# Ordering of the centred-token scratch buffer between chunks in the FFN layer norm of a hand-synchronised macaron (MoE, scan attention, MoE) kernel

A Trainium2 kernel in raw Bass, reviewed for correctness before it was run.

## The reference

~~~python
import numpy as np
import jax
import jax.numpy as jnp
def _softmax(x, axis=-1):
    return jax.nn.softmax(x, axis=axis)
def _gelu(x):
    return jax.nn.gelu(x, approximate=True)
def _silu(x):
    return jax.nn.silu(x)
def _sigmoid(x):
    return jax.nn.sigmoid(x)
def _layernorm(x, axis=-1, eps=1e-05):
    m = jnp.mean(x, axis=axis, keepdims=True)
    v = jnp.var(x, axis=axis, keepdims=True)
    return (x - m) / jnp.sqrt(v + eps)
def _scatter_add(tgt, idx, src, axis=0):
    return tgt.at[idx].add(src)
def _segment_sum(src, seg, n):
    return jax.ops.segment_sum(src, seg, n)
kernel_name = 'mk_macaron_d1_jaxref_r8_1eaaf5'
def setup_inputs(seed: int=0):
    np.random.seed(seed)
    _w = jnp.asarray
    def _L0_attn_setup():
        import jax, jax.numpy as jnp
        import numpy as np
        key = jax.random.key(seed)
        ks = jax.random.split(key, 5)
        Bsz, T, d = (8, 256, 128)
        x = jax.random.normal(ks[0], (Bsz, T, d), dtype=jnp.float32)
        W_in = jax.random.normal(ks[1], (d, d), dtype=jnp.float32) * (1.0 / np.sqrt(d))
        b_in = jnp.zeros((d,), dtype=jnp.float32)
        log_A = -jnp.ones((d,), dtype=jnp.float32)
        B_vec = jax.random.normal(ks[2], (d,), dtype=jnp.float32) * 0.05
        C = jax.random.normal(ks[3], (d, d), dtype=jnp.float32) * 0.05
        D = jnp.zeros((d,), dtype=jnp.float32)
        return {'x': x, 'W_in': W_in, 'b_in': b_in, 'log_A': log_A, 'B_vec': B_vec, 'C': C, 'D': D}
    _L0_attn_in = _L0_attn_setup()
    def _L0_ffn_setup():
        import jax, jax.numpy as jnp
        import numpy as np
        NUM_EXPERTS = 8
        EXPERT_CAPACITY = 2.0
        key = jax.random.key(seed)
        k1, k2, k3, k4 = jax.random.split(key, 4)
        B, T, C, H, E = (4, 512, 128, 512, NUM_EXPERTS)
        x = jax.random.normal(k1, (B, T, C), jnp.float32)
        gate_w = jax.random.normal(k2, (C, E), jnp.float32) * 0.02
        w1 = jax.random.normal(k3, (E, C, H), jnp.float32) * 0.02
        w2 = jax.random.normal(k4, (E, H, C), jnp.float32) * 0.02
        return {'x': x, 'gate_w': gate_w, 'w1': w1, 'w2': w2}
    _L0_ffn_in = _L0_ffn_setup()
    _d = {'L0_attn_x': _L0_attn_in['x'], 'L0_attn_W_in': _L0_attn_in['W_in'], 'L0_attn_b_in': _L0_attn_in['b_in'], 'L0_attn_log_A': _L0_attn_in['log_A'], 'L0_attn_B_vec': _L0_attn_in['B_vec'], 'L0_attn_C': _L0_attn_in['C'], 'L0_attn_D': _L0_attn_in['D'], 'L0_ffn_gate_w': _L0_ffn_in['gate_w'], 'L0_ffn_w1': _L0_ffn_in['w1'], 'L0_ffn_w2': _L0_ffn_in['w2']}
    _x0 = _d['L0_attn_x']
    _d['L0_attn_x'] = jax.random.normal(jax.random.fold_in(jax.random.key(seed), 1), (16, 256, 128), dtype=_x0.dtype)
    del _x0
    return _d
def reference(L0_attn_x, L0_attn_W_in, L0_attn_b_in, L0_attn_log_A, L0_attn_B_vec, L0_attn_C, L0_attn_D, L0_ffn_gate_w, L0_ffn_w1, L0_ffn_w2):
    def _L0_attn_ref(x, W_in, b_in, log_A, B_vec, C, D):
        import jax, jax.numpy as jnp
        import numpy as np
        u = jnp.einsum('btd,de->bte', x, W_in) + b_in
        A = -jnp.exp(log_A)
        b = u * B_vec
        a = jnp.broadcast_to(A, b.shape)
        def combine(e1, e2):
            a1, b1 = e1
            a2, b2 = e2
            return (a1 * a2, b1 * a2 + b2)
        _, h_seq = jax.lax.associative_scan(combine, (a, b), axis=1)
        y = jnp.einsum('bts,sd->btd', h_seq, C)
        return y + x * D
    def _L0_ffn_ref(x, gate_w, w1, w2):
        import jax, jax.numpy as jnp
        import numpy as np
        NUM_EXPERTS = 8
        EXPERT_CAPACITY = 2.0
        B, T, C = x.shape
        E = gate_w.shape[1]
        cap = int(EXPERT_CAPACITY * T / E)
        scores = jnp.einsum('BTC,CE->BTE', x, gate_w)
        probs = jax.nn.softmax(scores, axis=-1)
        probs_et = jnp.transpose(probs, (0, 2, 1))
        top_p, top_idx = jax.lax.top_k(probs_et, cap)
        xin = jnp.take_along_axis(x[:, None, :, :], top_idx[..., None], axis=2)
        h = jax.nn.gelu(jnp.einsum('BElC,ECH->BElH', xin, w1), approximate=False)
        y = jnp.einsum('BElH,EHC->BElC', h, w2)
        y = y * top_p[..., None]
        b_idx = jnp.arange(B)[:, None, None]
        out = jnp.zeros((B, T, C), x.dtype).at[b_idx, top_idx].add(y)
        return out
    x = L0_attn_x
    x = x + 0.5 * _L0_ffn_ref(_layernorm(x, axis=-1), L0_ffn_gate_w, L0_ffn_w1, L0_ffn_w2)
    x = x + _L0_attn_ref(_layernorm(x, axis=-1), L0_attn_W_in, L0_attn_b_in, L0_attn_log_A, L0_attn_B_vec, L0_attn_C, L0_attn_D)
    x = x + 0.5 * _L0_ffn_ref(_layernorm(x, axis=-1), L0_ffn_gate_w, L0_ffn_w1, L0_ffn_w2)
    return x
_drawn_inputs = setup_inputs
def setup_inputs(seed=0):
    import zlib
    import numpy as np
    out = dict(_drawn_inputs(seed))
    spreads = {'L0_attn_b_in': (0.0, 2.0), 'L0_attn_log_A': (-1.0, 0.6), 'L0_attn_D': (0.0, 0.1)}
    factors = {'L0_ffn_gate_w': 5.288, 'L0_ffn_w1': 4.719, 'L0_ffn_w2': 4.641}
    for name, (base, spread) in spreads.items():
        noise = np.random.default_rng([zlib.crc32(name.encode()), seed]).standard_normal(out[name].shape)
        drawn = base * np.exp(spread * noise) if base else spread * noise
        out[name] = jnp.asarray(drawn.astype(out[name].dtype))
    for name, factor in factors.items():
        out[name] = (out[name] * factor).astype(out[name].dtype)
    return out
~~~

## The kernel before

This version failed with a data race:

~~~text
RaceCondition: Single-core race (core 0)
WRITE(zf) without proper synchronization with prior op READ(zf) which is DVE instruction #17, but this WRITE is only synchronized with DVE instructions through #16.
Prior Instruction I-1012 : DVE TensorScalarPtr out=[dt.float16@xn_set:R[DVE_tmp_1010][[4096, 128], [1, 512]]] in=[dt.float32@zf_set:[[512, 128], [1, 512]], 1024, dt.float16@xn_set:R[DVE_tmp_1000][[4096, 128], [1, 512]]] op0=AluOpType.mult reverse0=False op1=AluOpType.subtract reverse1=False apply_transpose=False is_tensor_scalar_addr=False is_scalar_tensor_tensor=True is_tensor_tensor_scan=False negate_second_output=False  update:S[xn_ready]++1
Current Instruction I-956 : DVE TensorScalarPtr out=[dt.float32@zf_set:[[512, 128], [1, 512]]] in=[dt.float32@x_set:R[DVE_tmp_963][[4096, 128], [1, 512]], 1] op0=AluOpType.mult reverse0=False op1=AluOpType.bypass reverse1=False apply_transpose=False is_tensor_scalar_addr=False is_scalar_tensor_tensor=False is_tensor_tensor_scan=False negate_second_output=False  update:S[dve_chain]++1
~~~

~~~python
import numpy as np
from contextlib import ExitStack, contextmanager
import concourse.bass as bass
from concourse import mybir
FP32 = mybir.dt.float32
FP16 = mybir.dt.float16
INT32 = mybir.dt.int32
UINT32 = mybir.dt.uint32
ALU = mybir.AluOpType
ACT = mybir.ActivationFunctionType
AX = mybir.AxisListType
class Chain:
    def __init__(self, eng, sem):
        self.eng, self.sem = eng, sem
        self.base, self.local, self.offset = 0, 0, 0
    def link(self, instruction):
        instruction.then_inc(self.sem, 1)
        self.local += 1
        self.eng.wait_ge(self.sem, self.offset + self.base + self.local)
    @contextmanager
    def loop(self, start, end, links):
        self.base, self.local = self.base + self.local, 0
        with self.eng.Fori(start, end) as i:
            self.offset = i * links
            self.base -= start * links
            yield i
            assert self.local == links, (self.local, links)
            self.base += start * links
        self.base, self.local, self.offset = self.base + (end - start) * links, 0, 0
def macaron_kernel(nc, x_d, w_in_d, b_in_d, log_a_d, b_vec_d, c_d, d_d, gate_d, w1_d, w2_d, out_d):
    B, T, C = x_d.shape
    E, _, H = w1_d.shape
    P = 128
    TH = T // P
    CAP = 2 * T // E
    HB = B // 2
    NPH = 4
    NCH = 4
    CB = HB // NCH
    CT = CB * TH
    HT = HB * TH
    PAIRS = E // 2
    HC = H // P
    UNITS = 2 * PAIRS * 2
    SLOTS = HB * CAP
    ROUNDS = CAP // 8
    assert C == P and SLOTS == 512 and 2 * CAP == P and HC == 4 and NCH == PAIRS
    EPS = 1e-5
    LN_SCALE = 2.0 ** 10
    W_TOP = 2.0 ** 13
    Y_SCALE = 2.0 ** -23
    EXP_BITS = 0x7F800000
    ctx = ExitStack()
    with ctx:
        def sb(name, shape, dt=FP32):
            return ctx.enter_context(nc.sbuf_tensor(name, shape, dt))
        def sem(name):
            return ctx.enter_context(nc.semaphore(name))
        x = sb("x", [P, B * TH, C])
        w1f = sb("w1f", [P, E, H])
        w2f = sb("w2f", [P, E, HC, C])
        w1s = sb("w1s", [P, 2, E, H], FP16)
        w2s = sb("w2s", [P, 2, E, HC, C], FP16)
        gwf = sb("gwf", [P, E])
        gws = sb("gws", [P, 2, E], FP16)
        w_in = sb("w_in", [P, P])
        c_mat = sb("c_mat", [P, P])
        d_row = sb("d_row", [P, C])
        b_in = sb("b_in", [P, 1])
        b_vec = sb("b_vec", [P, 1])
        log_a = sb("log_a", [P, 1])
        exp_a = sb("exp_a", [P, 1])
        decay = sb("decay", [P, T])
        ident = sb("ident", [P, P])
        ident16 = sb("ident16", [P, P], FP16)
        iota = sb("iota", [P, T], FP16)
        half_neg = sb("half_neg", [P, CT])
        amax = sb("amax", [P, 4])
        amax_all = sb("amax_all", [P, 4])
        pow2 = sb("pow2", [P, 4])
        scale = sb("scale", [P, 4])
        gelu_scale = sb("gelu_scale", [P, 1])
        h_scale = sb("h_scale", [P, 1])
        exp_scale = sb("exp_scale", [P, 1])
        out_scale = sb("out_scale", [P, 1])
        mean = sb("mean", [P, CT])
        squares = sb("squares", [P, CT, C])
        var_eps = sb("var_eps", [P, CT])
        rstd = sb("rstd", [P, CT])
        mean_a = sb("mean_a", [P, CT])
        var_eps_a = sb("var_eps_a", [P, CT])
        rstd_a = sb("rstd_a", [P, CT])
        zf = sb("zf", [P, CT, C])
        xn = sb("xn", [P, 2, HT, C], FP16)
        xt = sb("xt", [P, CT, 2, P], FP16)
        za = sb("za", [P, CT, C])
        zd = sb("zd", [P, CT, C])
        zt = sb("zt", [P, CT * P])
        bt = sb("bt", [P, CT * P])
        hseq = sb("hseq", [P, CT * P])
        smax = sb("smax", [P, HT])
        sdiff = sb("sdiff", [P, HT, E])
        sexp = sb("sexp", [P, HT, E])
        ssum = sb("ssum", [P, HT])
        srec = sb("srec", [P, HT])
        probs = sb("probs", [P, HT, E])
        RW = HB * E
        ranked = sb("ranked", [RW, 2, T])
        top = sb("top", [RW, CAP])
        idx = sb("idx", [RW, CAP], UINT32)
        top2 = sb("top2", [RW, 2, CAP])
        idx2 = sb("idx2", [RW, 2, CAP])
        idx_s = sb("idx_s", [P, PAIRS, HB])
        top_s = sb("top_s", [P, PAIRS, HB])
        onehot = sb("onehot", [P, HB, PAIRS, T], FP16)
        onehot_t = sb("onehot_t", [P, 2, TH, PAIRS * P], FP16)
        xin = sb("xin", [P, 2, E, HB, CAP], FP16)
        hf = sb("hf", [P, 2, 2 * SLOTS])
        hs = sb("hs", [P, 4, 2, 2 * SLOTS], FP16)
        yt = sb("yt", [P, HB, 2, CAP])
        yf = sb("yf", [P, 2, 4, C])
        ys = sb("ys", [P, 2, HB, PAIRS, C], FP16)
        ps = ctx.enter_context(nc.psum_tensor("ps", [P, 8, 512], FP32))
        Y_BANK, TY_BANK, SIDE_BANK, SCORE_BANK = 4, 5, 6, 7
        side = ps[:, SIDE_BANK, :]
        side16 = side.bitcast(FP16).rearrange("p (t s c) -> p t s c", t=CT, s=2)
        score = ps[:, SCORE_BANK, 0:HT * E].rearrange("p (h b e) -> p h b e", h=TH, e=E)
        x_in = [sem(f"x_in{h}") for h in range(2)]
        gate_in, w1_in, w2_in, att_in = sem("gate_in"), sem("w1_in"), sem("w2_in"), sem("att_in")
        consts = sem("consts")
        amax_ready, amax_shared = sem("amax_ready"), sem("amax_shared")
        scales_ready, w_high, w_split = sem("scales_ready"), sem("w_high"), sem("w_split")
        gate_high, gate_split = sem("gate_high"), sem("gate_split")
        loga_exp, decay_ready = sem("loga_exp"), sem("decay_ready")
        dve_chain, act_chain, pool_chain = sem("dve_chain"), sem("act_chain"), sem("pool_chain")
        ln_var, ln_rstd, xn_ready = sem("ln_var"), sem("ln_rstd"), sem("xn_ready")
        xt_ready, xt_copied, scored = sem("xt_ready"), sem("xt_copied"), sem("scored")
        sdiff_ready, sexp_ready, probs_ready = sem("sdiff_ready"), sem("sexp_ready"), sem("probs_ready")
        pt_turned, topk_ready, topk_turned = sem("pt_turned"), sem("topk_ready"), sem("topk_turned")
        onehot_ready, turned, turned_copied = sem("onehot_ready"), sem("turned"), sem("turned_copied")
        gathered, high_copied, low_copied = sem("gathered"), sem("high_copied"), sem("low_copied")
        up_done, gelu_done, h_high, h_low = sem("up_done"), sem("gelu_done"), sem("h_high"), sem("h_low")
        down_done, y_copied = sem("down_done"), sem("y_copied")
        y_turned, y_weighed, y_split = sem("y_turned"), sem("y_weighed"), sem("y_split")
        scattered, x_updated = sem("scattered"), sem("x_updated")
        att_var, att_rstd, z_ready, xd_added = sem("att_var"), sem("att_rstd"), sem("z_ready"), sem("xd_added")
        zt_ready, zt_copied, u_ready = sem("zt_ready"), sem("zt_copied"), sem("u_ready")
        hseq_ready, v_ready, v_added = sem("hseq_ready"), sem("v_ready"), sem("v_added")
        out_sent = sem("out_sent")
        CREDIT = 2
        def tiles_of(half, i):
            return bass.ds(half * HT + i * CT, CT) if not isinstance(i, int) else slice(half * HT + i * CT, half * HT + (i + 1) * CT)
        def at(i, n):
            return bass.ds(i, n) if not isinstance(i, int) else slice(i, i + n)
        block = ctx.enter_context(nc.Block())
        @block.sync
        def _(sp):
            xv = x_d.rearrange("b (h p) c -> p (b h) c", p=P)
            ov = out_d.rearrange("b (h p) c -> p (b h) c", p=P)
            q = HT // 2
            for k in range(2):
                sp.dma_start(x[:, k * q:(k + 1) * q, :], xv[:, k * q:(k + 1) * q, :]).then_inc(x_in[0], 16)
            sp.dma_start(gwf[:, :], gate_d).then_inc(gate_in, 16)
            sp.dma_start(w1f[:, :, :], w1_d.rearrange("e c h -> c e h")).then_inc(w1_in, 16)
            sp.dma_start(w2f[:, :, :, :], w2_d.rearrange("e (k p) c -> p e k c", p=P)).then_inc(w2_in, 16)
            sp.dma_start(x[:, HT:2 * HT, :], xv[:, HT:2 * HT, :]).then_inc(x_in[1], 16)
            sp.dma_start(w_in[:, :], w_in_d).then_inc(att_in, 16)
            sp.dma_start(c_mat[:, :], c_d).then_inc(att_in, 16)
            sp.dma_start(d_row[:, :], d_d.rearrange("(a c) -> a c", a=1).broadcast_to([P, C])).then_inc(att_in, 16)
            for dst, src in ((b_in, b_in_d), (b_vec, b_vec_d), (log_a, log_a_d)):
                sp.dma_start(dst[:, :], src.rearrange("(c a) -> c a", a=1)).then_inc(att_in, 16)
            for half in range(2):
                for k in range(2):
                    lo = half * HT + k * q
                    sp.wait_ge(x_updated, CREDIT + (2 + half) * HB + (k + 1) * HB // 2)
                    sp.dma_start(ov[:, lo:lo + q, :], x[:, lo:lo + q, :]).then_inc(out_sent, 16)
            sp.wait_ge(out_sent, 4 * 16)
        @block.gpsimd
        def _(pool):
            chain = Chain(pool, pool_chain)
            chain.link(nc.gpsimd.memset(ident[:, :], 0.0))
            chain.link(nc.gpsimd.affine_select(out=ident[:, :], in_=ident[:, :], compare_op=ALU.not_equal,
                                               fill=1.0, base=0, pattern=[[-1, P]], channel_multiplier=1))
            nc.gpsimd.tensor_copy(ident16[:, :], ident[:, :]).then_inc(consts, 1)
            nc.gpsimd.memset(half_neg[:, :], -0.5).then_inc(consts, 1)
            nc.gpsimd.iota(iota[:, :], pattern=[[1, T]], base=0, channel_multiplier=0,
                           allow_small_or_imprecise_dtypes=True).then_inc(consts, 1)
            pool.wait_ge(consts, 3)
            def ffn_rstd(c):
                pool.wait_ge(ln_var, c + 1)
                nc.gpsimd.tensor_tensor(rstd[:, :], var_eps[:, :], half_neg[:, :], ALU.pow).then_inc(ln_rstd, 1)
            def att_rstd_pool(a):
                pool.wait_ge(att_var, a + 1)
                nc.gpsimd.tensor_tensor(rstd_a[:, :], var_eps_a[:, :], half_neg[:, :], ALU.pow).then_inc(att_rstd, 1)
            def att_skip(a, half, i):
                pool.wait_ge(z_ready, a + 1)
                tiles = tiles_of(half, i)
                chain.link(nc.gpsimd.tensor_tensor(zd[:, :, :], za[:, :, :],
                                                   d_row[:, :].unsqueeze(1).broadcast_to([P, CT, C]), ALU.mult))
                nc.gpsimd.tensor_tensor(x[:, tiles, :], x[:, tiles, :], zd[:, :, :], ALU.add).then_inc(xd_added, 1)
            def y_parts(p, i):
                for g in range(2):
                    n = (p * PAIRS + i) * 2 + g
                    pool.wait_ge(y_weighed, 1 + n + 1)
                    hi, lo = (ys[:, part, 4 * g:4 * g + 4, at(i, 1), :] for part in range(2))
                    src = yf[:, g, :, :].unsqueeze(2)
                    chain.link(nc.gpsimd.tensor_copy(hi, src))
                    nc.gpsimd.tensor_tensor(lo, src, hi, ALU.subtract).then_inc(y_split, 1)
            pool.nop().then_inc(y_split, CREDIT)
            pool.wait_ge(amax_ready, 1)
            nc.gpsimd.partition_all_reduce(amax_all[:, 2:3], amax[:, 2:3], P, bass.bass_isa.ReduceOp.max).then_inc(amax_shared, 1)
            with pool.Fori(0, NCH) as i:
                ffn_rstd(i)
            pool.wait_ge(amax_ready, 2)
            nc.gpsimd.partition_all_reduce(amax_all[:, 0:2], amax[:, 0:2], P, bass.bass_isa.ReduceOp.max).then_inc(amax_shared, 1)
            pool.wait_ge(att_in, 6 * 16)
            for p in range(NPH):
                with chain.loop(0, PAIRS, 2) as i:
                    y_parts(p, i)
                if 0 < p < 3:
                    with chain.loop(0, NCH, 1) as i:
                        att_rstd_pool((p - 1) * NCH + i)
                        att_skip((p - 1) * NCH + i, p - 1, i)
                        ffn_rstd((p + 1) * NCH + i)
                elif p == 0:
                    with pool.Fori(0, NCH) as i:
                        ffn_rstd((p + 1) * NCH + i)
        @block.scalar
        def _(act):
            chain = Chain(act, act_chain)
            def xt_copy(c):
                act.wait_ge(xt_ready, c + 1)
                nc.scalar.copy(xt[:, :, :, :], side16).then_inc(xt_copied, 1)
            def zt_copy(a):
                act.wait_ge(zt_ready, a + 1)
                nc.scalar.copy(zt[:, :], side).then_inc(zt_copied, 1)
            def softmax_exp(ph):
                act.wait_ge(sdiff_ready, ph + 1)
                nc.scalar.activation(sexp[:, :, :], sdiff[:, :, :], ACT.Exp, scale=exp_scale[:, :]).then_inc(sexp_ready, 1)
            def turned_copy(p, b, k):
                act.wait_ge(turned, p * HB + b + 1)
                if not (p == 0 and isinstance(b, int) and b < 2):
                    act.wait_ge(gathered, p * HB + b - 1)
                nc.scalar.copy(onehot_t[:, k, :, :].rearrange("p h s -> p (h s)"),
                               ps[:, Y_BANK + k, :].bitcast(FP16)).then_inc(turned_copied, 1)
            def high_copy(p, b, k):
                act.wait_ge(gathered, p * HB + b + 1)
                nc.scalar.copy(xin[:, 0, :, at(b, 1), :],
                               ps[:, 2 * k, :].rearrange("p (e o s) -> p e o s", e=E, o=1)).then_inc(high_copied, 1)
            def gelu(p, i, u):
                n = p * UNITS + i * 4 + u
                act.wait_ge(up_done, n + 1)
                act.wait_ge(h_low, n + 1)
                nc.scalar.activation(hf[:, u % 2, :], ps[:, 2 * (u % 2):2 * (u % 2) + 2, :].rearrange("p a b -> p (a b)"),
                                     ACT.Gelu, scale=gelu_scale[:, :]).then_inc(gelu_done, 1)
                if u in ACT_HIGH:
                    act.wait_ge(gelu_done, CREDIT + n + 1)
                    nc.scalar.activation(hs[:, u, 0, :], hf[:, u % 2, :], ACT.Copy, scale=h_scale[:, :]).then_inc(h_high, 1)
            def y_copy(p, i, k):
                act.wait_ge(down_done, p * E + i * 2 + k + 1)
                nc.scalar.copy(yt[:, :, k, :], ps[:, Y_BANK, :].rearrange("p (b s) -> p b s", b=HB)).then_inc(y_copied, 1)
            act.nop().then_inc(high_copied, CREDIT)
            act.nop().then_inc(gelu_done, CREDIT)
            act.nop().then_inc(y_copied, 1)
            act.wait_ge(gate_in, 16)
            act.wait_ge(scales_ready, 1)
            nc.scalar.activation(gws[:, 0, :], gwf[:, :], ACT.Copy, scale=scale[:, 2:3]).then_inc(gate_high, 1)
            with act.Fori(0, NCH) as i:
                xt_copy(i)
            softmax_exp(0)
            act.wait_ge(att_in, 6 * 16)
            nc.scalar.activation(exp_a[:, :], log_a[:, :], ACT.Exp).then_inc(loga_exp, 1)
            act.wait_ge(scales_ready, 2)
            act.wait_ge(w1_in, 16)
            act.wait_ge(w2_in, 16)
            nc.scalar.activation(w1s[:, 0, :, :], w1f[:, :, :], ACT.Copy, scale=scale[:, 0:1]).then_inc(w_high, 1)
            nc.scalar.activation(w2s[:, 0, :, :, :], w2f[:, :, :, :], ACT.Copy, scale=scale[:, 1:2]).then_inc(w_high, 1)
            for p in range(NPH):
                turned_copy(p, 0, 0)
                turned_copy(p, 1, 1)
                with act.Fori(0, HB // 2 - 1) as i:
                    high_copy(p, 2 * i, 0)
                    turned_copy(p, 2 * i + 2, 0)
                    high_copy(p, 2 * i + 1, 1)
                    turned_copy(p, 2 * i + 3, 1)
                high_copy(p, HB - 2, 0)
                high_copy(p, HB - 1, 1)
                for u in range(3):
                    gelu(p, 0, u)
                with act.Fori(0, PAIRS - 1) as i:
                    gelu(p, i, 3)
                    gelu(p, i + 1, 0)
                    y_copy(p, i, 0)
                    gelu(p, i + 1, 1)
                    gelu(p, i + 1, 2)
                    y_copy(p, i, 1)
                gelu(p, PAIRS - 1, 3)
                y_copy(p, PAIRS - 1, 0)
                y_copy(p, PAIRS - 1, 1)
                if p < NPH - 1:
                    with act.Fori(0, NCH) as i:
                        if p > 0:
                            zt_copy((p - 1) * NCH + i)
                        xt_copy((p + 1) * NCH + i)
                    softmax_exp(p + 1)
        @block.vector
        def _(dve):
            chain = Chain(dve, dve_chain)
            link = chain.link
            def centre(tiles, z, total, ve, ready):
                link(nc.vector.tensor_scalar(z[:, :, :], x[:, tiles, :], 1.0, None, ALU.mult))
                link(nc.vector.tensor_reduce(total[:, :], z[:, :, :], AX.X, ALU.add))
                link(nc.vector.tensor_scalar(total[:, :], total[:, :], 1.0 / C, None, ALU.mult))
                link(nc.vector.tensor_tensor(z[:, :, :], z[:, :, :], total[:, :].unsqueeze(2).broadcast_to([P, CT, C]), ALU.subtract))
                link(nc.vector.tensor_tensor(squares[:, :, :], z[:, :, :], z[:, :, :], ALU.mult))
                link(nc.vector.tensor_reduce(total[:, :], squares[:, :, :], AX.X, ALU.add))
                nc.vector.tensor_scalar(ve[:, :], total[:, :], 1.0 / C, EPS, ALU.mult, ALU.add).then_inc(ready, 1)
            def normalise(z, r):
                return nc.vector.tensor_tensor(z[:, :, :], z[:, :, :], r[:, :].unsqueeze(2).broadcast_to([P, CT, C]), ALU.mult)
            def ffn_norm(c, half, i):
                centre(tiles_of(half, i), zf, mean, var_eps, ln_var)
                dve.wait_ge(ln_rstd, c + 1)
                link(normalise(zf, rstd))
                hi, lo = (xn[:, part, at(i * CT, CT), :] for part in range(2))
                link(nc.vector.tensor_scalar(hi, zf[:, :, :], LN_SCALE, None, ALU.mult))
                nc.vector.scalar_tensor_tensor(lo, zf[:, :, :], LN_SCALE, hi, ALU.mult, ALU.subtract).then_inc(xn_ready, 1)
            def att_chunk(a, half, i):
                centre(tiles_of(half, i), za, mean_a, var_eps_a, att_var)
                dve.wait_ge(att_rstd, a + 1)
                normalise(za, rstd_a).then_inc(z_ready, 1)
                dve.wait_ge(u_ready, a + 1)
                link(nc.vector.tensor_scalar(bt[:, :], side, b_in[:, :], b_vec[:, :], ALU.add, ALU.mult))
                for b in range(CB):
                    rows = slice(b * T, (b + 1) * T)
                    last = nc.vector.tensor_tensor_scan(hseq[:, rows], decay[:, :], bt[:, rows], 0.0, ALU.mult, ALU.add)
                last.then_inc(hseq_ready, 1)
                dve.wait_ge(v_ready, a + 1)
                dve.wait_ge(xd_added, a + 1)
                xs = x[:, tiles_of(half, i), :]
                nc.vector.tensor_tensor(xs, side.rearrange("p (t c) -> p t c", t=CT), xs, ALU.add).then_inc(v_added, 1)
                dve.wait_ge(v_added, a + 1)
            def softmax_topk(ph):
                dve.wait_ge(scored, (ph + 1) * NCH)
                sc = score.rearrange("p h b e -> p (h b) e")
                link(nc.vector.tensor_reduce(smax[:, :], sc, AX.X, ALU.max))
                nc.vector.tensor_tensor(sdiff[:, :, :], sc, smax[:, :].unsqueeze(2).broadcast_to([P, HT, E]),
                                        ALU.subtract).then_inc(sdiff_ready, 1)
                dve.wait_ge(sexp_ready, ph + 1)
                link(nc.vector.tensor_reduce(ssum[:, :], sexp[:, :, :], AX.X, ALU.add))
                link(nc.vector.reciprocal(srec[:, :], ssum[:, :]))
                nc.vector.tensor_tensor(probs[:, :, :], sexp[:, :, :], srec[:, :].unsqueeze(2).broadcast_to([P, HT, E]),
                                        ALU.mult).then_inc(probs_ready, 1)
                dve.wait_ge(pt_turned, ph + 1)
                link(nc.vector.tensor_copy(ranked[:, 0, :], side[0:RW, 0:T]))
                for r in range(ROUNDS):
                    best = top[:, at(8 * r, 8)]
                    link(nc.vector.max(best, ranked[:, 0, :]))
                    nc.vector.max_index(idx[:, at(8 * r, 8)], best, ranked[:, 0, :])
                    link(nc.vector.match_replace(ranked[:, 0, :], best, ranked[:, 0, :], -1.0))
                nc.vector.tensor_copy(idx2[:, :, :], idx[:, :].unsqueeze(1).broadcast_to([RW, 2, CAP]))
                nc.vector.tensor_scalar(top2[:, :, :], top[:, :].unsqueeze(1).broadcast_to([RW, 2, CAP]), Y_SCALE, None,
                                        ALU.mult).then_inc(topk_ready, 1)
                dve.wait_ge(topk_turned, ph + 1)
                for dst, at0 in ((idx_s, 0), (top_s, RW)):
                    src = side[:, at0:at0 + RW].rearrange("p (b q o) -> p o q b", q=PAIRS, o=2)
                    for par in range(2):
                        rows = slice(par * CAP, (par + 1) * CAP)
                        last = nc.vector.tensor_copy(dst[rows, :, :], src[rows, par, :, :])
                link(last)
            def build(p, b):
                for q in range(PAIRS):
                    last = nc.vector.tensor_scalar(onehot[:, at(b, 1), q, :], iota[:, :].unsqueeze(1),
                                                   idx_s[:, q, at(b, 1)], None, ALU.is_equal)
                last.then_inc(onehot_ready, 1)
            def low_copy(p, b, k):
                dve.wait_ge(gathered, p * HB + b + 1)
                nc.vector.tensor_scalar(xin[:, 1, :, at(b, 1), :],
                                        ps[:, 2 * k + 1, :].rearrange("p (e o s) -> p e o s", e=E, o=1),
                                        1.0, None, ALU.mult).then_inc(low_copied, 1)
            def h_parts(p, i, u):
                n = p * UNITS + i * 4 + u
                if u not in ACT_HIGH:
                    dve.wait_ge(gelu_done, CREDIT + n + 1)
                    nc.vector.tensor_scalar(hs[:, u, 0, :], hf[:, u % 2, :], h_scale[:, :], None, ALU.mult).then_inc(h_high, 1)
                dve.wait_ge(h_high, n + 1)
                nc.vector.scalar_tensor_tensor(hs[:, u, 1, :], hf[:, u % 2, :], h_scale[:, :], hs[:, u, 0, :],
                                               ALU.mult, ALU.subtract).then_inc(h_low, 1)
            def y_weigh(p, i, g):
                n = (p * PAIRS + i) * 2 + g
                dve.wait_ge(y_turned, n + 1)
                dve.wait_ge(y_split, n + 1)
                nc.vector.tensor_tensor(yf[:, g, :, :], ps[:, TY_BANK, :].rearrange("p (b c) -> p b c", b=4),
                                        top_s[:, at(i, 1), 4 * g:4 * g + 4].rearrange("p o b -> p (o b)").unsqueeze(2).broadcast_to([P, 4, C]),
                                        ALU.mult).then_inc(y_weighed, 1)
            def x_update(p, b, k):
                dve.wait_ge(scattered, p * HB + b + 1)
                xs = x[:, at((p % 2) * HT + b * TH, TH), :]
                nc.vector.scalar_tensor_tensor(xs, ps[:, 2 * k, 0:TH * C].rearrange("p (h c) -> p h c", h=TH),
                                               out_scale[:, :], xs, ALU.mult, ALU.add).then_inc(x_updated, 1)
            dve.nop().then_inc(low_copied, CREDIT)
            dve.nop().then_inc(h_low, CREDIT)
            dve.nop().then_inc(y_weighed, 1)
            dve.nop().then_inc(x_updated, CREDIT)
            def pow2_scale(cols, n):
                dve.wait_ge(amax_shared, n)
                link(nc.vector.tensor_scalar(pow2[:, cols].bitcast(INT32), amax_all[:, cols].bitcast(INT32),
                                             EXP_BITS, None, ALU.bitwise_and))
                link(nc.vector.tensor_scalar(pow2[:, cols], pow2[:, cols], 2.0 ** -100, None, ALU.max))
                link(nc.vector.reciprocal(scale[:, cols], pow2[:, cols]))
                link(nc.vector.tensor_scalar(scale[:, cols], scale[:, cols], W_TOP, None, ALU.mult))
            dve.wait_ge(gate_in, 16)
            nc.vector.tensor_reduce(amax[:, 2:3], gwf[:, :], AX.X, ALU.max, apply_absolute_value=True).then_inc(amax_ready, 1)
            pow2_scale(slice(2, 3), 1)
            nc.vector.tensor_scalar(exp_scale[:, :], pow2[:, 2:3], 1.0 / (W_TOP * LN_SCALE), None, ALU.mult).then_inc(scales_ready, 1)
            dve.wait_ge(gate_high, 1)
            nc.vector.scalar_tensor_tensor(gws[:, 1, :], gwf[:, :], scale[:, 2:3], gws[:, 0, :],
                                           ALU.mult, ALU.subtract).then_inc(gate_split, 1)
            dve.wait_ge(x_in[0], 2 * 16)
            with chain.loop(0, NCH, 8) as i:
                ffn_norm(i, 0, i)
            dve.wait_ge(w1_in, 16)
            nc.vector.tensor_reduce(amax[:, 0:1], w1f[:, :, :], AX.XY, ALU.max, apply_absolute_value=True)
            dve.wait_ge(w2_in, 16)
            nc.vector.tensor_reduce(amax[:, 1:2], w2f[:, :, :, :], AX.XYZ, ALU.max, apply_absolute_value=True).then_inc(amax_ready, 1)
            pow2_scale(slice(0, 2), 2)
            nc.vector.tensor_scalar(h_scale[:, :], scale[:, 0:1], 2.0 ** -6, None, ALU.mult)
            nc.vector.tensor_scalar(out_scale[:, :], pow2[:, 0:1], pow2[:, 1:2],
                                    0.5 * 2.0 ** 6 / (W_TOP * W_TOP * Y_SCALE), ALU.mult, ALU.mult)
            nc.vector.tensor_scalar(gelu_scale[:, :], pow2[:, 0:1], 1.0 / (W_TOP * LN_SCALE), None, ALU.mult).then_inc(scales_ready, 1)
            softmax_topk(0)
            dve.wait_ge(w_high, 2)
            nc.vector.scalar_tensor_tensor(w1s[:, 1, :, :], w1f[:, :, :], scale[:, 0:1], w1s[:, 0, :, :], ALU.mult, ALU.subtract)
            nc.vector.scalar_tensor_tensor(w2s[:, 1, :, :, :].rearrange("p e k c -> p (e k c)"),
                                           w2f[:, :, :, :].rearrange("p e k c -> p (e k c)"), scale[:, 1:2],
                                           w2s[:, 0, :, :, :].rearrange("p e k c -> p (e k c)"),
                                           ALU.mult, ALU.subtract).then_inc(w_split, 1)
            dve.wait_ge(loga_exp, 1)
            nc.vector.memset(decay[:, :], -1.0).then_inc(decay_ready, 1)
            dve.wait_ge(decay_ready, 1)
            link(nc.vector.tensor_scalar(decay[:, :], decay[:, :], exp_a[:, :], None, ALU.mult))
            dve.wait_ge(x_in[1], 16)
            dve.wait_ge(consts, 3)
            for p in range(NPH):
                build(p, 0)
                build(p, 1)
                with dve.Fori(0, HB // 2 - 1) as i:
                    build(p, 2 * i + 2)
                    low_copy(p, 2 * i, 0)
                    build(p, 2 * i + 3)
                    low_copy(p, 2 * i + 1, 1)
                low_copy(p, HB - 2, 0)
                low_copy(p, HB - 1, 1)
                for u in range(4):
                    h_parts(p, 0, u)
                with dve.Fori(0, PAIRS - 1) as i:
                    h_parts(p, i + 1, 0)
                    h_parts(p, i + 1, 1)
                    h_parts(p, i + 1, 2)
                    y_weigh(p, i, 0)
                    y_weigh(p, i, 1)
                    h_parts(p, i + 1, 3)
                y_weigh(p, PAIRS - 1, 0)
                y_weigh(p, PAIRS - 1, 1)
                with dve.Fori(0, HB // 2) as i:
                    x_update(p, 2 * i, 0)
                    x_update(p, 2 * i + 1, 1)
                dve.wait_ge(x_updated, CREDIT + (p + 1) * HB)
                if p < NPH - 1:
                    with chain.loop(0, NCH, 8 if p == 0 else 15) as i:
                        if p > 0:
                            att_chunk((p - 1) * NCH + i, p - 1, i)
                        ffn_norm((p + 1) * NCH + i, (p + 1) % 2, i)
                    softmax_topk(p + 1)
        @block.tensor
        def _(pe):
            def att_turn(a):
                pe.wait_ge(z_ready, a + 1)
                for t in range(CT):
                    last = nc.tensor.transpose(side[:, t * P:(t + 1) * P], za[:, t, :], ident[:, :])
                last.then_inc(zt_ready, 1)
            def att_in_proj(a):
                pe.wait_ge(zt_copied, a + 1)
                nc.tensor.matmul(side, w_in[:, :], zt[:, :], start=True, stop=True).then_inc(u_ready, 1)
            def att_out_proj(a):
                pe.wait_ge(hseq_ready, a + 1)
                for t in range(CT):
                    last = nc.tensor.matmul(side[:, t * P:(t + 1) * P], hseq[:, t * P:(t + 1) * P], c_mat[:, :],
                                            start=True, stop=True)
                last.then_inc(v_ready, 1)
            def xn_turn(c, i):
                pe.wait_ge(xn_ready, c + 1)
                for t in range(CT):
                    for part in range(2):
                        last = nc.tensor.transpose(side16[:, t, part, :], xn[:, part, i * CT + t, :], ident16[:, :])
                last.then_inc(xt_ready, 1)
            def scores(c, i):
                pe.wait_ge(xt_copied, c + 1)
                for t in range(CT):
                    dst = score[:, t % TH, i * CB + t // TH, :]
                    for k, (a, b) in enumerate(((0, 0), (0, 1), (1, 0))):
                        last = nc.tensor.matmul(dst, xt[:, t, a, :], gws[:, b, :], start=(k == 0), stop=(k == 2))
                last.then_inc(scored, 1)
            def turn_probs(ph):
                pe.wait_ge(probs_ready, ph + 1)
                for h in range(TH):
                    last = nc.tensor.transpose(side[0:RW, h * P:(h + 1) * P],
                                               probs[:, h * HB:(h + 1) * HB, :].rearrange("p b e -> p (b e)"), ident[:, :])
                last.then_inc(pt_turned, 1)
                pe.wait_ge(topk_ready, ph + 1)
                for k, m in enumerate((idx2, top2)):
                    last = nc.tensor.transpose(side[:, k * RW:(k + 1) * RW], m[:, :, :].rearrange("r a s -> r (a s)"),
                                               ident[0:RW, 0:RW])
                last.then_inc(topk_turned, 1)
            def turn_onehot(p, b, k):
                pe.wait_ge(onehot_ready, p * HB + b + 1)
                dst = ps[:, Y_BANK + k, :].bitcast(FP16).rearrange("p (h q s) -> p h q s", h=TH, q=PAIRS)
                for h in range(TH):
                    for q in range(PAIRS):
                        last = nc.tensor.transpose(dst[:, h, q, :], onehot[:, b, q, h * P:(h + 1) * P], ident16[:, :])
                last.then_inc(turned, 1)
            def gather(p, b, k):
                pe.wait_ge(turned_copied, p * HB + b + 1)
                pe.wait_ge(high_copied, p * HB + b + 1)
                pe.wait_ge(low_copied, p * HB + b + 1)
                for part in range(2):
                    for h in range(TH):
                        last = nc.tensor.matmul(ps[:, 2 * k + part, :], xn[:, part, b * TH + h, :], onehot_t[:, k, h, :],
                                                start=(h == 0), stop=(h == TH - 1))
                last.then_inc(gathered, 1)
            def up(p, i, u):
                n = p * UNITS + i * 4 + u
                pe.wait_ge(gelu_done, n + 1)
                e = i * 2 + u // 2
                for j in range(2):
                    cols = slice((2 * (u % 2) + j) * P, (2 * (u % 2) + j + 1) * P)
                    for k, (a, b) in enumerate(((0, 0), (0, 1), (1, 0))):
                        last = nc.tensor.matmul(ps[:, 2 * (u % 2) + j, :], w1s[:, a, e, cols],
                                                xin[:, b, e, :, :].rearrange("p b s -> p (b s)"),
                                                start=(k == 0), stop=(k == 2))
                last.then_inc(up_done, 1)
            def down(p, i, u):
                n = p * UNITS + i * 4 + u
                e = i * 2 + u // 2
                pe.wait_ge(h_low, CREDIT + n + 1)
                if u % 2 == 0:
                    pe.wait_ge(y_copied, p * E + e + 1)
                for j in range(2):
                    for k, (a, b) in enumerate(((0, 0), (1, 0), (0, 1))):
                        last = nc.tensor.matmul(ps[:, Y_BANK, :], w2s[:, a, e, 2 * (u % 2) + j, :],
                                                hs[:, u, b, j * SLOTS:(j + 1) * SLOTS],
                                                start=(u % 2 == 0 and j == 0 and k == 0), stop=(u % 2 == 1 and j == 1 and k == 2))
                if u % 2 == 1:
                    last.then_inc(down_done, 1)
            def turn_y(p, i, g):
                n = (p * PAIRS + i) * 2 + g
                pe.wait_ge(y_copied, 1 + p * E + i * 2 + 2)
                pe.wait_ge(y_weighed, n + 1)
                for b in range(4):
                    last = nc.tensor.transpose(ps[:, TY_BANK, b * P:(b + 1) * P], yt[:, 4 * g + b, :, :].rearrange("p a s -> p (a s)"), ident[:, :])
                last.then_inc(y_turned, 1)
            def scatter(p, b, k):
                pe.wait_ge(x_updated, p * HB + b + 1)
                for h in range(TH):
                    for q in range(PAIRS):
                        for part in range(2):
                            last = nc.tensor.matmul(ps[:, 2 * k, h * C:(h + 1) * C], onehot[:, b, q, h * P:(h + 1) * P],
                                                    ys[:, part, b, q, :], start=(q == 0 and part == 0),
                                                    stop=(q == PAIRS - 1 and part == 1))
                last.then_inc(scattered, 1)
            pe.wait_ge(consts, 3)
            pe.wait_ge(gate_split, 1)
            with pe.Fori(0, NCH) as i:
                xn_turn(i, i)
                scores(i, i)
            turn_probs(0)
            for p in range(NPH):
                turn_onehot(p, 0, 0)
                with pe.Fori(0, HB // 2 - 1) as i:
                    turn_onehot(p, 2 * i + 1, 1)
                    gather(p, 2 * i, 0)
                    turn_onehot(p, 2 * i + 2, 0)
                    gather(p, 2 * i + 1, 1)
                turn_onehot(p, HB - 1, 1)
                gather(p, HB - 2, 0)
                gather(p, HB - 1, 1)
                pe.wait_ge(high_copied, CREDIT + (p + 1) * HB)
                pe.wait_ge(low_copied, CREDIT + (p + 1) * HB)
                pe.wait_ge(w_split, 1)
                for u in range(4):
                    up(p, 0, u)
                down(p, 0, 0)
                with pe.Fori(0, PAIRS - 1) as i:
                    for u in range(1, 4):
                        up(p, i + 1, u - 1)
                        down(p, i, u)
                    up(p, i + 1, 3)
                    turn_y(p, i, 0)
                    down(p, i + 1, 0)
                    turn_y(p, i, 1)
                for u in range(1, 4):
                    down(p, PAIRS - 1, u)
                turn_y(p, PAIRS - 1, 0)
                turn_y(p, PAIRS - 1, 1)
                pe.wait_ge(y_split, CREDIT + (p + 1) * PAIRS * 2)
                with pe.Fori(0, HB // 2) as i:
                    scatter(p, 2 * i, 0)
                    scatter(p, 2 * i + 1, 1)
                if p < NPH - 1:
                    if p == 1:
                        pe.wait_ge(att_in, 6 * 16)
                    with pe.Fori(0, NCH) as i:
                        if p > 0:
                            a = (p - 1) * NCH + i
                            att_turn(a)
                            att_in_proj(a)
                            att_out_proj(a)
                            pe.wait_ge(v_added, a + 1)
                        xn_turn((p + 1) * NCH + i, i)
                        scores((p + 1) * NCH + i, i)
                    turn_probs(p + 1)
ACT_HIGH = (0, 2)
_INS = ['L0_attn_x', 'L0_attn_W_in', 'L0_attn_b_in', 'L0_attn_log_A', 'L0_attn_B_vec', 'L0_attn_C', 'L0_attn_D',
        'L0_ffn_gate_w', 'L0_ffn_w1', 'L0_ffn_w2']
def kernel(**inputs):
    import numpy as _np
    import concourse.bacc as _bacc
    from concourse import mybir as _mybir
    from concourse.bass_utils import run_bass_kernel_spmd as _run
    nc = _bacc.Bacc("TRN2", target_bir_lowering=False, num_devices=1)
    arrays, args = {}, []
    for name in _INS:
        a = _np.ascontiguousarray(inputs[name])
        arrays[f"in_{name}_dram"] = a
        args.append(nc.dram_tensor(f"in_{name}_dram", a.shape, _mybir.dt.from_np(a.dtype), kind="ExternalInput").ap())
    shape = inputs['L0_attn_x'].shape
    out = nc.dram_tensor("out_dram", shape, _mybir.dt.float32, kind="ExternalOutput").ap()
    macaron_kernel(nc, *args, out)
    r = _run(nc, [arrays], core_ids=[0])
    return r.results[0]["out_dram"]
~~~

## The change

The FFN layer norm uses one scratch tile, `zf`, for every chunk of four token tiles. It writes the normalised tokens as an fp16 high part and low part into `xn`. The change makes the Vector engine wait on `xn_ready` after the low part, so that the next chunk starts refilling `zf` only when its last reader has completed. The semaphore already counts one increment per chunk, so the wait value is `c + 1`.

~~~diff
--- before.py
+++ after.py
@@ -323,8 +323,9 @@
                 link(normalise(zf, rstd))
                 hi, lo = (xn[:, part, at(i * CT, CT), :] for part in range(2))
                 link(nc.vector.tensor_scalar(hi, zf[:, :, :], LN_SCALE, None, ALU.mult))
                 nc.vector.scalar_tensor_tensor(lo, zf[:, :, :], LN_SCALE, hi, ALU.mult, ALU.subtract).then_inc(xn_ready, 1)
+                dve.wait_ge(xn_ready, c + 1)
             def att_chunk(a, half, i):
                 centre(tiles_of(half, i), za, mean_a, var_eps_a, att_var)
                 dve.wait_ge(att_rstd, a + 1)
                 normalise(za, rstd_a).then_inc(z_ready, 1)
~~~

## The check

The check is the build for the chip, then a run in the instruction-level simulator with its race detector on. The run must end, and the outputs must be finite and agree with the reference within bounds. The ways it can end:

A. it passes
B. a data race: two accesses to the same memory (SBUF, PSUM or DRAM) that nothing orders, a PSUM bank conflict among them
C. a semaphore race: a wait that different increments can meet, or an increment or clear that is not ordered with a wait and can change what the wait sees
D. deadlock or hang: instructions wait on each other for ever, whether the build finds the cycle, the simulator stops, or the run times out
E. NaN or inf turns up in an output or on the way
F. wrong values: finite, but they differ from the reference by more than the check allows
G. a read of memory that was never written or still holds another tile's data, or an access out of bounds
H. the build refuses the kernel: no space, an operand or instruction that the hardware rules do not allow, or a check of the builder such as low-precision accumulation
I. the chip stops the program with an error

## The review, before the run

**What the old report says about the detector.** Vector instruction #17 read `zf`, and the next Vector instruction wrote it with knowledge only through #16. These two adjacent Vector instructions therefore need a wait or an explicit drain between the read and the later write. Counting fits: 7 Vector instructions before the loop plus 10 per trip makes the `lo` split #17. Every unlinked Vector pair is likely to be judged the same way.

**The changed area.** `lo` increments `xn_ready` once per chunk, and only the Vector engine increments it. `dve.wait_ge(xn_ready, c + 1)` follows that increment in program order, so it cannot hang and it covers exactly that reader. `mean` and `var_eps` are ordered through `ln_var` to `ln_rstd`. `squares` is linked. The link counts still match: 8 per trip (6 + 1 + 1), and 15 with `att_chunk` (6 + 1 + 8). The `zf` race is closed.

**The place that deserves the least trust: `softmax_topk`.** Each of the eight rounds runs:
- `link(nc.vector.max(best, ranked[:, 0, :]))`
- `nc.vector.max_index(idx[:, at(8 * r, 8)], best, ranked[:, 0, :])`, with no link
- `link(nc.vector.match_replace(ranked[:, 0, :], best, ranked[:, 0, :], -1.0))`

`max_index` reads `ranked[:, 0, :]`, and `match_replace` overwrites the same bytes as the next Vector instruction. The last wait before it is the link on `max`.

Continuing the count: 7 + 40 = 47 after the norm loop, 49 after the two weight reductions, 53 after `pow2_scale` and 56 after the three scales. Then `smax` to `probs` are 57–61, the copy into `ranked` is 62, `max` 63, `max_index` 64 and `match_replace` 65. Instruction 65 writes what 64 reads, but is ordered only through 63. Vector waits for nothing between 64 and 65, so no indirect path helps.

`ranked` is declared `[RW, 2, T]`, which has room for alternating planes, but only plane 0 is used. This is the same read-then-write pattern as the `zf` report.

**Before that point.**
- `xt`/`side`: `xt_ready` and `xt_copied` alternate PE and ACT each trip. Safe.
- `rstd`: Pool's next write follows the next `ln_var`, which follows the linked `normalise`. Safe.
- `score`: DVE waits for `scored` to reach 4, one increment per chunk. Each three-matmul group closes before the next starts in that bank. Safe.
- `sdiff`, `sexp`, `probs`: each passes through a ready semaphore and back. Safe.
- Input DMAs: waits use the full totals, 32 for `x_in[0]` and 96 for `att_in`. Safe.

**Later places.**
- `h_high` has two incrementers: ACT for u = 0, 2 and DVE for u = 1, 3. ACT's increment for u = 2 needs only `h_low` ≥ 3, meaning unit 0 is finished. It is not ordered after DVE's increment for u = 1, so the wait for 2 could be met by ACT's two increments. This is a real doubt, but it comes after the first top-k.
- `hf`: two slots, with `h_low` given two credits. Safe.
- `hs`: `up(i+1, u)` follows `down(i, u)` on PE. Safe.
- Banks 4 and 5: reuse is ordered by `turned_copied`, `y_copied` and `y_weighed`. Safe.
- Banks 0–3: `high_copied`, `low_copied`, `gelu_done` and `x_updated` cover reuse. Safe.
- `yf`: `y_split` with two credits matches two slots. Safe.
- Attention: `xd_added`, `v_ready` and `v_added` order `x`, `zd` and `side`. Safe.
- Output DMAs wait for the x_updates of phases 2 and 3. Safe.

**Layouts and numerics.** Token t = h·128 + p holds through `probs`, `ranked` and `onehot`. The scan uses −exp(log_A). The high and low fp16 split keeps the top-k scores close to fp32. No uninitialised read found; plane 1 of `ranked` is never read. The build already succeeded before the change, and a wait of this form was already in use.

Chances: A 6%, B 85%, C 4%, D 1%, E 0.5%, F 2%, G 0.5%, H 0.5%, I 0.5%.

Forecast: B

## The result

The version failed with a semaphore race.

~~~text
SemaphoreRace: Activation (I-466) increments semaphore 139:h_high from 2 to 3 and is not ordered after DVE (I-1255)'s wait for it >= 2, which can be met by DVE (I-1253) (incremented it to 2) and also by this update: on hardware the wait may pass after either.
~~~

## The repair

A later version passed the same check. Against the failing version:

~~~diff
--- before.py
+++ after.py
@@ -382,8 +382,9 @@
                 n = p * UNITS + i * 4 + u
                 if u not in ACT_HIGH:
                     dve.wait_ge(gelu_done, CREDIT + n + 1)
-                    nc.vector.tensor_scalar(hs[:, u, 0, :], hf[:, u % 2, :], h_scale[:, :], None, ALU.mult).then_inc(h_high, 1)
-                dve.wait_ge(h_high, n + 1)
+                    link(nc.vector.tensor_scalar(hs[:, u, 0, :], hf[:, u % 2, :], h_scale[:, :], None, ALU.mult))
+                else:
+                    dve.wait_ge(h_high, (p * PAIRS + i) * len(ACT_HIGH) + ACT_HIGH.index(u) + 1)
                 nc.vector.scalar_tensor_tensor(hs[:, u, 1, :], hf[:, u % 2, :], h_scale[:, :], hs[:, u, 0, :],
                                                ALU.mult, ALU.subtract).then_inc(h_low, 1)
             def y_weigh(p, i, g):
@@ -453,7 +454,7 @@
                 low_copy(p, HB - 1, 1)
                 for u in range(4):
                     h_parts(p, 0, u)
-                with dve.Fori(0, PAIRS - 1) as i:
+                with chain.loop(0, PAIRS - 1, 4 - len(ACT_HIGH)) as i:
                     h_parts(p, i + 1, 0)
                     h_parts(p, i + 1, 1)
                     h_parts(p, i + 1, 2)
~~~

## Which parts matter

Each of these was run through the same check:

- only the part of the repair at lines 385 to 386 (from `nc.vector.tensor_scalar(hs[:, u, 0, :], hf[:, u % 2, :], h_scale[:, :]`) of the failing version: failed with a data race ("RaceCondition: Single-core race (core 0) / READ(hs) without proper synchronization with prior op WRITE(hs) which is DVE instruction #152, but this READ is only synchronized with DVE instructions through #150. / Prior Instruction I-1280 : DVE TensorScalarPtr wait:S[gelu_done]>=R[DVE_tmp_1277] out=[dt.float16@hs_set+2048:[[8192, 128], [1, 1024]]] in=[dt.float32@hf_set+1024:[[2048, 128], [1, 1024]], dt.float32@h_scale_set:[[1, 128], [1, 1]]] op0=AluOpType.mult reverse0=False op1=AluOpType.bypass reverse1=False apply_transpose=False is_tensor_scalar_addr=Fal")
- only the part of the repair at lines 456 to 456 (from `with dve.Fori(0, PAIRS - 1) as i:`) of the failing version: was refused by the build ("AssertionError: (0, 2) /   line 638, in kernel: macaron_kernel(nc, *args, out) /   line 306, in macaron_kernel: @block.vector")

## Why

**The fault.** `h_high` is one semaphore with two incrementers. In `gelu`, the Scalar engine increments it for u = 0 and 2 (`ACT_HIGH = (0, 2)`). In `h_parts`, the Vector engine increments it for u = 1 and 3, then every unit waits with `dve.wait_ge(h_high, n + 1)`. That value assumes the increments arrive in unit order, and nothing enforces this.

Take p = 0, i = 0, u = 1, so n = 1 and the wait is for 2.
- Scalar's increment for u = 0 brings the count to 1. Vector waits for it, then issues `lo` of unit 0, which increments `h_low`.
- Vector waits `gelu_done >= CREDIT + 2`, issues the high part of unit 1 (increment on completion), then waits `h_high >= 2`.
- Scalar's unit 2 needs `up_done >= 3` and `h_low >= 3`. With two credits, `h_low >= 3` means only that unit 0's low part is done. PE's `up` for unit 2 waits `gelu_done >= 3`, which means only that gelu 0 is done. Neither depends on Vector's high part of unit 1.

Scalar's increments for units 0 and 2 can therefore add up to 2 while Vector's unit 1 write is still running. In the simulated order Vector came second (to 2) and Scalar third (2 to 3). The checker objects that this third increment is not ordered after the wait for 2 and could have met it. The wait for unit 3 has the same hole: Scalar's next increment, for n = 4, needs `h_low >= 5`, which covers the low parts up to unit 2 and no further. The even units are safe, because Vector's later increments follow the wait in program order and Scalar's next one needs the waiting unit's low part.

**The repair.** It gives each engine its own semaphore. Odd units use `link(...)`, which counts on `dve_chain`, incremented only by Vector. Even units wait for `(p * PAIRS + i) * len(ACT_HIGH) + ACT_HIGH.index(u) + 1`, a count of Scalar increments alone. Each wait can now be met only by the write it names, so this is a cure and not a way of silencing the check.

`chain.loop(0, PAIRS - 1, 4 - len(ACT_HIGH))` makes the link values advance per trip. The partial runs decide that it is needed. Without it, `link` inside a plain `Fori` waits for a constant, which is already met on the second trip.

Vector instruction numbers confirm this:
- The count is 56 before `softmax_topk(0)`, 92 after it, and 96 after the weight splits and `decay`.
- The builds and low copies bring it to 136, and the four units before the loop to 142.
- Trip i = 0 is #143 to #150. Trip i = 1 has `lo` of u = 0 at #151 and the high part of u = 1 at #152.

The message names write #152, at offset 2048 of `hs`, which is u = 1, part 0. It says the read is ordered only through #150. That fits: `gelu` for that unit waited for the low part two units back, which is #150. The loop change alone is refused with `(0, 2)`, since no link is then traced.

**What has nothing to do with it.** `dve.wait_ge(xn_ready, c + 1)` closes the earlier `zf` race. The `h_high` lines were already in the version before, and that run stopped earlier.

**Not settled.** Why the checker accepts `max_index` reading `ranked` without a link before `match_replace` writes it. The later version passed without a change there.

## On a chip

It may do harm: if the wait is met by Scalar's unit 2 increment, the low-part instruction reads `hs[:, 1, 0, :]` while the preceding Vector instruction may still be writing it, and the Trainium skill (VectorE: DVE Perf Modes) reports stale reads measured for a same-engine read-after-write with no semaphore, in a `[P, 1]` scalar operand and in the tail of a tile; this full-tile read is not among the cases it lists. By the code, Scalar must first finish a gelu and a copy over 1024 columns, so the Vector write would usually land sooner, but nothing guarantees it. No chip run is shown.

## The review in hindsight

The review found the actual fault and worked it out correctly: "the wait for 2 could be met by ACT's two increments". It still chose letter B and gave C only 4%, because "This is a real doubt, but it comes after the first top-k".

The step that went wrong is "This is the same read-then-write pattern as the `zf` report". A rule drawn from one report was taken to cover the `max_index`/`match_replace` pair, and 85% rested on it. The run got past that pair to the first expert units, and the later version passed with `softmax_topk` unchanged.

The two cases are not identical in the code. The `zf` refill does not read `zf`, while `match_replace` reads and writes `ranked` in place, and the skill page describes such match operations as two instructions. Whether either difference matters is not shown, but both were reason not to treat the match as certain.

The `h_high` argument needed no such rule. Two engines incrementing one semaphore, with no chain from Vector's unit 1 increment or its wait to Scalar's unit 2 increment, is visible in `gelu` and `h_parts`. It deserved most of the weight.

The verdict on the `zf` change, the counts of 8 and 15 links, and the Vector numbering up to the top-k all held.

## What to carry to other kernels

When two engines increment one semaphore and a waiter uses a running total, check for each wait whether a later increment by the other engine could supply the count; here the two credits left room for it. Give each incrementing engine its own semaphore and count only its increments.

When a chained wait is added inside a hardware loop, on a semaphore that only counts up, its value must advance with the loop index, or later trips find it already met. After one reported race is fixed, lines that the earlier run never reached are still unchecked.
